# A change to a kernel

A Trainium2 kernel in raw Bass. Each change is traced through the code before it is run; then its result is given, and at the end why.

## The inputs

From the reference program:

~~~python
kernel_name = 'mk_perceiver_d4_seqx_r4_0a58b2'
~~~

The reference program's inputs, by name, type and shape:

~~~text
x: float32 [1, 128, 256]
ctx_768: float32 [1, 12544, 192]
mask_BxS2_bf1: bool [1, 12544]
L0_xattn_Wq: float32 [256, 256]
L0_xattn_Wk: float32 [192, 256]
L0_xattn_Wv: float32 [192, 256]
L0_xattn_Wo: float32 [256, 256]
L0_attn_W_qkv: float32 [768, 256]
L0_attn_b_qkv: float32 [768]
L0_attn_W_out: float32 [256, 256]
L0_attn_b_out: float32 [256]
L0_attn_W_gate: float32 [256, 256]
L0_attn_b_gate: float32 [256]
L0_attn_scale_gain: float32 [11, 16]
L0_attn_W_qscale: float32 [11, 16]
L0_attn_identity_bypass: float32 [16]
L0_ffn_gate_w: float32 [8, 256]
L0_ffn_w_gate: float32 [8, 1024, 256]
L0_ffn_w_up: float32 [8, 1024, 256]
L0_ffn_w_down: float32 [8, 256, 1024]
L1_xattn_Wq: float32 [256, 256]
L1_xattn_bq: float32 [256]
L1_xattn_Wk: float32 [192, 256]
L1_xattn_bk: float32 [256]
L1_xattn_Wv: float32 [192, 256]
L1_xattn_bv: float32 [256]
L1_xattn_Wo: float32 [256, 256]
L1_xattn_bo: float32 [256]
L1_attn_w_qkv: float32 [256, 768]
L1_attn_wo: float32 [256, 256]
L1_attn_lambda_q1: float32 [16]
L1_attn_lambda_q2: float32 [16]
L1_attn_lambda_k1: float32 [16]
L1_attn_lambda_k2: float32 [16]
L1_attn_norm_w: float32 [16, 16]
L1_ffn_router_w: float32 [8, 256]
L1_ffn_w1: float32 [8, 1024, 256]
L1_ffn_b1: float32 [8, 1024]
L1_ffn_w2: float32 [8, 256, 1024]
L1_ffn_b2: float32 [8, 256]
L2_xattn_Wq: float32 [256, 256]
L2_xattn_bq: float32 [256]
L2_xattn_Wk: float32 [192, 256]
L2_xattn_bk: float32 [256]
L2_xattn_Wv: float32 [192, 256]
L2_xattn_bv: float32 [256]
L2_xattn_Wo: float32 [256, 256]
L2_xattn_bo: float32 [256]
L2_attn_wq: float32 [256, 256]
L2_attn_wk: float32 [256, 256]
L2_attn_wv: float32 [256, 256]
L2_attn_wo: float32 [256, 256]
L2_ffn_Ws: float32 [256, 8]
L2_ffn_bs: float32 [8]
L2_ffn_W1: float32 [8, 256, 1024]
L2_ffn_b1: float32 [8, 1024]
L2_ffn_W2: float32 [8, 1024, 256]
L2_ffn_b2: float32 [8, 256]
L3_xattn_Wq: float32 [256, 1024]
L3_xattn_Wk: float32 [192, 1024]
L3_xattn_Wv: float32 [192, 1024]
L3_xattn_Wo: float32 [1024, 256]
L3_xattn_bo: float32 [256]
L3_xattn_q_down: float32 [256, 32]
L3_xattn_q_up: float32 [32, 1024]
L3_xattn_q_alpha: float32 [1]
L3_xattn_k_down: float32 [192, 32]
L3_xattn_k_up: float32 [32, 1024]
L3_xattn_k_alpha: float32 [1]
L3_xattn_v_down: float32 [192, 32]
L3_xattn_v_up: float32 [32, 1024]
L3_xattn_v_alpha: float32 [1]
L3_xattn_o_down: float32 [1024, 32]
L3_xattn_o_up: float32 [32, 256]
L3_xattn_o_alpha: float32 [1]
L3_xattn_Wk_ipa: float32 [192, 1024]
L3_xattn_Wv_ipa: float32 [192, 1024]
L3_attn_w_q: float32 [16, 64, 256]
L3_attn_w_k: float32 [16, 64, 256]
L3_attn_w_v: float32 [16, 64, 256]
L3_attn_w_o: float32 [1024, 256]
L3_ffn_Wg: float32 [256, 8]
L3_ffn_W1: float32 [8, 256, 1024]
L3_ffn_b1: float32 [8, 1024]
L3_ffn_W2: float32 [8, 1024, 256]
L3_ffn_b2: float32 [8, 256]
L3_ffn_Ws1: float32 [256, 1024]
L3_ffn_bs1: float32 [1024]
L3_ffn_Ws2: float32 [1024, 256]
L3_ffn_bs2: float32 [256]
~~~

## The kernel

This version passes the check below. Parts that the changes do not touch are left out, as marked.

~~~python
from contextlib import ExitStack
import numpy as np
import concourse.bass as bass
from concourse import mybir
F32 = mybir.dt.float32
BF16 = mybir.dt.bfloat16
F32R = mybir.dt.float32r
U8 = mybir.dt.uint8
U32 = mybir.dt.uint32
I32 = mybir.dt.int32
ALU = mybir.AluOpType
ACT = mybir.ActivationFunctionType
AX = mybir.AxisListType
T = 128
D = 256
DG = D // 128
H = 16
HD = D // H
C = 192
C1 = C - 128
NK = 12544
CH = 1792
NCH = NK // CH
TPC = CH // 128
# ... lines 25 to 27 left out
VW = HD + 1
SEG = 6 * HD
# ... lines 30 to 32 left out
class Stage:
    def __init__(self, nc, ctx, tag):
        self.nc, self.ctx, self.tag, self.sems = nc, ctx, tag, {}
    def sem(self, name):
        if name not in self.sems:
            self.sems[name] = self.nc.alloc_semaphore(f"{self.tag}_{name}")
        return self.sems[name]
    def sb(self, name, shape, dt=F32):
        return self.ctx.enter_context(self.nc.sbuf_tensor(f"{self.tag}_{name}", shape, dt))
# ... lines 42 to 51 left out
def at_least(eng, sem, value):
    if isinstance(value, int) and value <= 0:
        return
    eng.wait_ge(sem, value)
# ... lines 56 to 62 left out
def dram(ap, offset, pattern):
    return bass.AP(ap.tensor, offset, pattern)
def bank(g, n, lo=0, hi=BANK):
    return g.ps[:, n * BANK + lo:n * BANK + hi]
# ... lines 67 to 83 left out
        last = pe.transpose(bank(g, 7, k * 128, k * 128 + 128), g.xn[:, k * 128:k * 128 + 128], g.ident)
# ... lines 85 to 87 left out
        st = Stage(nc, ctx, "setup")
# ... lines 89 to 117 left out
def project_context(nc, g, a):
    NL = 3
    W = CH // 2
# ... lines 121 to 124 left out
    with ExitStack() as ctx:
        st = Stage(nc, ctx, "proj")
        sem, written = st.sem, g.drain.sem
        mask8, maskf = st.sb("mask8", [128, NK // 128], U8), st.sb("maskf", [128, NK // 128])
        some = st.sb("some", [128, 1])
        drop, drop_bf = st.sb("drop", [128, NK // 128]), st.sb("drop_bf", [128, NK // 128], BF16)
# ... lines 131 to 147 left out
        qparts = spare[:, DG * D + 2 * D:DG * D + 2 * D + 3 * D // 2].bitcast(BF16).rearrange("p (i n) -> p i n", i=3)
# ... lines 149 to 163 left out
        def _(sp):
            def load(i):
# ... lines 166 to 168 left out
                sp.dma_start(raw_a[i % 2][:], a["ctxT"][0:128, keys]).then_inc(sem(f"ctx{i % 2}"), 16)
                for copy in range(2):
                    sp.dma_start(raw_b[i % 2][copy * C1:copy * C1 + C1, :], a["ctxT"][128:C, keys])\
                      .then_inc(sem(f"ctx{i % 2}"), 16)
            def load_weights(l, w, name, landed):
                cols = slice(l * D, l * D + D)
                sp.dma_start(w_a[:, w, cols], a[f"L{l}_xattn_{name}"][0:128, :]).then_inc(landed, 16)
                for copy in range(2):
                    sp.dma_start(w_b[copy * C1:copy * C1 + C1, w, cols], a[f"L{l}_xattn_{name}"][128:C, :])\
                      .then_inc(landed, 16)
            def store_parts(u):
# ... lines 180 to 182 left out
                dst = dram(g.key_parts, ((l * 3) * D + k * 128) * NK + i * W, [[NK, 128], [D * NK, 3], [1, W]])
                sp.dma_start(dst, parts[u % RING][:]).then_inc(written(f"parts_out{u % RING}"), 16)
# ... lines 185 to 188 left out
            for l in range(1, NL):
                for k in range(DG):
                    sp.dma_start(bk[:, l, k:k + 1], dram(a[f"L{l}_xattn_bk"], 128 * k, [[1, 128], [1, 1]]))\
# ... lines 192 to 196 left out
            sp.dma_start(dram(g.mask_row, 0, [[NK // 128, 128], [1, NK // 128]]), drop_bf[:])\
# ... lines 198 to 206 left out
        def _(pe):
            def key_tile(i, n):
# ... lines 209 to 211 left out
                for j, (w, x) in enumerate(((wh_a, high_a), (wh_a, low_a), (wl_a, high_a), (wh_b, both_b), (wl_b, both_b))):
# ... lines 213 to 216 left out
            def value_tile(i, t):
# ... lines 218 to 220 left out
                for j, (x, w) in enumerate(((high_a, wh_a), (high_a, wl_a), (low_a, wh_a), (both_b, wh_b), (both_b, wl_b))):
# ... lines 222 to 234 left out
            for k in range(DG):
                for j in range(DG):
                    last = pe.matmul(bank(g, 4, k * T, k * T + T), wq[:, j, k * 128:k * 128 + 128],
                                     g.xnT[:, j, :], start=(j == 0), stop=(j == DG - 1), skip_group_check=True)
# ... lines 239 to 256 left out
        def _(act):
# ... lines 258 to 263 left out
            def middle(u):
                act.wait_ge(sem("rest"), u + 1)
                act.copy(parts[u % RING][:, 1, :], rest[u % 2][:]).then_inc(sem("middle"), 1)
# ... lines 267 to 274 left out
            def round_key_weights(l):
                cols = slice(l * D, l * D + D)
                act.wait_ge(sem(f"key_weights{l}"), KEY_LOADS[l])
                act.copy(wh_a[:, 0, cols], w_a[:, 0, cols]).then_inc(sem("key_weights_rounded"), 1)
                act.copy(wh_b[:, 0, cols], w_b[:, 0, cols]).then_inc(sem("key_weights_rounded"), 1)
            def round_value_weights():
                act.wait_ge(sem("value_weights"), 16 * 3 * NL)
                act.copy(wh_a[:, 1, :], w_a[:, 1, :]).then_inc(sem("value_weights_rounded"), 1)
                act.copy(wh_b[:, 1, :], w_b[:, 1, :]).then_inc(sem("value_weights_rounded"), 1)
            def store_values(c, l):
                act.wait_ge(sem("values"), TPC * (c + 1))
                dst = dram(g.values, l * g.layer_values + c * 128 * H * TPC * VW,
                           [[H * TPC * VW, 128], [1, H * TPC * VW]])
                src = values[c % 2][:, l * H:l * H + H, :, :].rearrange("p h t e -> p (h t e)")
                act.dma_start(dst, src).then_inc(written(f"values_out{l}_{c % 2}"), 16)
            act.dma_start(mask8[:], a["mask"].rearrange("(p n) -> p n", p=128)).then_inc(sem("mask"), 16)
            act.dma_start(w_a[:, 0, 0:D], a["L0_xattn_Wk"][0:128, :]).then_inc(sem("key_weights0"), 16)
            for copy in range(2):
                act.dma_start(w_b[copy * C1:copy * C1 + C1, 0, 0:D], a["L0_xattn_Wk"][128:C, :])\
# ... lines 294 to 305 left out
            act.wait_ge(sem("qparts"), 1)
            act.dma_start(dram(g.query_parts, 0, [[T, 128], [D * T, 3], [128 * T, DG], [1, T]]),
                          qparts.rearrange("p i (k t) -> p i k t", k=DG)).then_inc(written("query_out"), 16)
# ... lines 309 to 321 left out
        def _(dve):
# ... lines 323 to 349 left out
            def split_query():
                link(dve.tensor_copy(qparts[:, 0, :], q))
                link(dve.tensor_tensor(qrest, q, qparts[:, 0, :], ALU.subtract))
                link(dve.tensor_copy(qparts[:, 1, :], qrest))
                dve.tensor_tensor(qparts[:, 2, :], qrest, qparts[:, 1, :], ALU.subtract).then_inc(sem("qparts"), 1)
# ... lines 355 to 406 left out
        def _(pool):
            norm_gpsimd(pool, g, st)
            for l in range(1, NL):
                cols = slice(l * D, l * D + D)
                for i, (w, high, low) in enumerate(((w_a, wh_a, wl_a), (w_b, wh_b, wl_b))):
# ... lines 412 to 420 left out
    return pool.tensor_tensor(out, in_, g.zeros[:, 0:in_.shape[1]], ALU.add)
def streamed_cross_attention(layer):
    masked, biased = layer == 0, layer > 0
    prepares = layer == 2
    FLOOR = -1e20 if masked else -3.4e38
    FIRST = 1 if masked else 0
# ... lines 427 to 433 stand in the diff
    RING = DEEP * NCH
    LEAD = 9
    NU = H * NCH
    GROUP = 4
    NG = NU * TPC // GROUP
    HELD = 4 * TPC
# ... lines 440 to 446 left out
    def stage(nc, g, a):
        with ExitStack() as ctx:
            st = Stage(nc, ctx, name)
            sem = st.sem
            if masked:
                st.adopt(g.drain)
            if not masked:
# ... lines 454 to 459 stand in the diff
            tops = st.sb("tops", [T, 2, 2 * NCH + 1])
            maxrest = st.sb("maxrest", [T, 1])
            maxparts = [st.sb(f"maxparts{i}", [T, 32], BF16) for i in range(2)]
            max_rows = [st.sb(f"max_rows{i}", [T, 32], BF16) for i in range(2)]
            q_stack = st.sb("q_stack", [128, H, T], BF16)
            keys = st.sb("keys", [128, RING, CH], BF16)
# ... lines 466 to 480 left out
            if prepares:
                n3 = "L3_xattn_"
                k_up, v_up = probs[0:RANK, 0:ID], probs[0:RANK, ID:2 * ID]
                k_downT, v_downT = probs[0:RANK, 2 * ID:2 * ID + C], probs[0:RANK, 2 * ID + C:2 * ID + 2 * C]
                at = 2 * ID + 2 * C
                wk_ipa_a, wv_ipa_a = probs[:, at:at + ID], probs[:, at + ID:at + 2 * ID]
                at += 2 * ID
                wk_ipa_b, wv_ipa_b = probs[0:C1, at:at + ID], probs[0:C1, at + ID:at + 2 * ID]
                at += 2 * ID
                ipa_a, ipa_b = probs[:, at:at + IPA], probs[0:C1, at + IPA:at + 2 * IPA]
                at += 2 * IPA
                rep_a, rep_b = probs[:, at:at + H * IPA], probs[0:C1, at + H * IPA:at + 2 * H * IPA]
            def stack_rows(eng, row):
                src = dram(g.query_parts, QUERY_ROWS[row] * D * T, [[T, HD], [HD * T, H], [1, T]])
                eng.dma_start(q_stack[row:SEG:6, :, :], src).then_inc(sem("stack"), 16)
            def ones_rows(eng, slot, n, landed):
                eng.dma_start(keys[P1:P2, slot:slot + n, :], dram(g.ones_row, 0, [[0, 3], [0, n], [1, CH]]))\
                   .then_inc(landed, 16)
            def mask_rows(eng, slot, landed):
                eng.dma_start(keys[SEG:P1, slot:slot + NCH, :],
                              dram(g.mask_row, 0, [[NK, 1], [CH, NCH], [1, CH]])).then_inc(landed, 16)
# ... lines 502 to 507 left out
            def fill_values(eng, h, c, n):
                slot = h % DEEP * NCH + c
                src = dram(g.values, layer * g.layer_values + (c * 128 * H + h) * TPC * VW,
                           [[H * TPC * VW, 128], [128 * H * TPC * VW, n], [1, TPC * VW]])
                eng.dma_start(values[:, slot:slot + n, :, :].rearrange("p n t e -> p n (t e)"), src)\
                   .then_inc(sem(f"values{h % DEEP}_{c}"), 16)
            @block.sync
            def _(sp):
                def fill_keys(h, c, n):
                    slot, landed = h % DEEP * NCH + c, sem(f"fill{h % DEEP}_{c}" if h > 1 else f"first{h}_{c}")
                    for row, part in enumerate(KEY_ROWS):
                        src = dram(g.key_parts, ((layer * 3 + part) * D + h * HD) * NK + c * CH,
                                   [[NK, HD], [1, n * CH]])
                        dst = keys[row:SEG:6, slot:slot + n, :].rearrange("p n k -> p (n k)")
                        sp.dma_start(dst, src).then_inc(landed, 16)
                if masked:
# ... lines 524 to 533 left out
                    ones_rows(sp, 2 * NCH, NCH, sem("late_rows"))
                    mask_rows(sp, 2 * NCH, sem("late_rows"))
                else:
                    for c, n in PAIRS:
                        fill_keys(0, c, n)
                    for c, n in PAIRS:
# ... lines 540 to 545 stand in the diff
                            if h >= DEEP:
                                sp.wait_ge(sem("scores"), -(-((h - DEEP) * NCH + c + n) * TPC // GROUP))
                            fill_keys(h, c, n)
                        if h > DEEP:
                            sp.wait_ge(sem("sums"), (h - 1 - DEEP) * NCH + c + n)
                        fill_values(sp, h - 1, c, n)
            @block.tensor
            def _(pe):
                if not masked:
# ... lines 555 to 563 left out
                if prepares:
                    pe.wait_ge(sem("low_rank"), 16 * 7)
                    for i in range(IG):
                        pe.matmul(bank(g, 4 + i // 2, i % 2 * C, i % 2 * C + C), k_up[:, i * 128:i * 128 + 128], k_downT,
                                  start=True, stop=True, skip_group_check=True).then_inc(sem("wk_in_psum"), 1)
                    for j in range(2):
                        cols = slice(j * BANK, j * BANK + BANK)
                        pe.matmul(bank(g, j), v_downT[:, 0:128], v_up[:, cols], start=True, stop=True)
# ... lines 572 to 586 stand in the diff
                        last = pe.matmul(top_slot(n)[:, s, :], q_stack[0:P1, h, :],
                                         keys[0:P1, v % RING, key:key + WIN // 2], start=True, stop=True)
                    last.then_inc(sem("top"), 1)
                def scores(k):
                    h = (k * GROUP + GROUP - 1) // (NCH * TPC)
# ... lines 592 to 597 stand in the diff
                    for i in range(GROUP):
                        tile = k * GROUP + i
                        u, key = tile // TPC, tile % TPC * 128
                        last = pe.matmul(score_bank(k)[:, i * 128:i * 128 + 128], keys[0:P2, u % RING, key:key + 128],
                                         q_stack[0:P2, u // NCH, :], start=True, stop=True, skip_group_check=True)
                    last.then_inc(sem("scores"), 1)
                def sums(u):
# ... lines 605 to 613 left out
                    for t in range(first, end):
                        row, at = 32 * (t % 4), (h * NCH * TPC + t) % HELD * 128
                        last = pe.matmul(sum_bank[row:row + VW, :], values[:, (h * NCH + t // TPC) % RING, t % TPC, :],
                                         probs[:, at:at + 128], start=(t < 4), stop=(t >= NCH * TPC - 4),
                                         skip_group_check=True)
                    last.then_inc(sem("sums"), 1)
                def gather(heads):
                    for h in heads:
                        pe.wait_ge(sem("tiles"), h + 1)
                        pe.matmul(gathered[:, h * VW:h * VW + VW], tiles[:, h, :], g.sel[:, 0:VW],
# ... lines 624 to 630 stand in the diff
                        last = pe.matmul(out, wk_ipa_b[:, cols], ipa_b, start=False, stop=True, skip_group_check=True)
                    last.then_inc(sem("k_ipa_in_psum"), 1)
                def ipa_values(j):
                    pe.wait_ge(sem("rep"), 2)
                    cols, out = slice(j * BANK, j * BANK + BANK), bank(g, 5 + j)[0:H * IPA, :]
                    pe.matmul(out, rep_a, wv_ipa_a[:, cols], start=True, stop=False)
                    pe.matmul(out, rep_b, wv_ipa_b[:, cols], start=False, stop=True).then_inc(sem("v_ipa_in_psum"), 1)
                for u in range(-LEAD, NU + 2):
                    v, k = u + LEAD, (u * TPC + GROUP // 2) // GROUP
                    ahead, now = v < NU, 0 <= u < NU
                    if prepares and u == -5:
                        ipa_keys()
                    if prepares and u in (-4, -3):
# ... lines 644 to 646 left out
                        scores(k + 1)
                    if ahead:
                        top(v, 0)
                    if now:
                        scores(k + 2)
                    if ahead:
# ... lines 653 to 658 stand in the diff
                    if 1 <= u <= NU:
                        sums(u - 1)
# ... lines 661 to 668 stand in the diff
                            act.dma_start(dst, a[n3 + name3]).then_inc(sem("low_rank"), 16)
# ... lines 670 to 681 stand in the diff
                        mask_rows(act, p * NCH, sem("mask_rows"))
                    act.wait_ge(sem("stack_zero"), 1)
                    act.dma_start(q_stack[SEG:P1, :, :],
                                  g.ones_bf[0:1, :].unsqueeze(1).to_broadcast([1, H, T]))\
# ... lines 686 to 700 stand in the diff
                        act.wait_ge(sem("v_ipa_in_psum"), j + 1)
                        act.copy(g.v_ipa[:, j * BANK:j * BANK + BANK], bank(g, 5 + j)[0:H * IPA, :])\
                           .then_inc(sem("v_ipa"), 1)
                if masked:
                    for l in range(1, 3):
                        dst = dram(g.values, l * g.layer_values + (NCH - 1) * 128 * H * TPC * VW,
                                   [[H * TPC * VW, 128], [1, H * TPC * VW]])
                        src = g.held[:, l * H:l * H + H, :, :].rearrange("p h t e -> p (h t e)")
                        act.dma_start(dst, src).then_inc(g.drain.sem(f"values_out{l}_0"), 16)
# ... lines 710 to 714 left out
                def copy_tiles(h):
                    act.wait_ge(sem("sums"), NCH * (h + 1))
                    act.copy(tiles[:, h, :], sum_bank).then_inc(sem("tiles"), 1)
# ... lines 718 to 727 left out
                if masked:
                    for l in range(1, 3):
                        values_drained(act, l, (0,))
            @block.gpsimd
            def _(pool):
                link = chain(pool, sem("pool_step"))
# ... lines 734 to 739 stand in the diff
                for i in range(2):
                    link(pool.memset(maxparts[i][:], 1.0))
                def split(h):
                    pool.wait_ge(sem("negmax"), h + 1)
                    at_least(pool, sem("turned"), h - 1)
                    m, n, parts = neg_all[:, h:h + 1], 3 * h, maxparts[h % 2][:, FIRST:FIRST + 3]
# ... lines 746 to 754 left out
                def place(h):
                    pool.wait_ge(sem("turned"), h + 1)
                    for i in range(4):
                        pool.tensor_copy(q_stack[96:100, h, 32 * i:32 * i + 32], max_rows[h % 2][32 * i:32 * i + 4, :])\
                            .then_inc(sem("shifted"), 1)
                        pool.wait_ge(sem("shifted"), 4 * h + i + 1)
                def mask_values():
                    v = g.v_ipa.rearrange("p (h d) -> p h d", h=H)
                    pool.wait_ge(sem("v_ipa"), 2)
                    link(pool.affine_select(out=v, in_=v, compare_op=ALU.is_ge, fill=0.0, base=0,
                                            pattern=[[-IPA, H], [0, DH3]], channel_multiplier=1))
                    link(pool.affine_select(out=v, in_=v, compare_op=ALU.is_ge, fill=0.0, base=IPA - 1,
                                            pattern=[[IPA, H], [0, DH3]], channel_multiplier=-1))
                if prepares:
                    pool.wait_ge(sem("ipa_loads"), 16 * 6)
                    for out, in_, parts in ((rep_a, ipa_a, 128), (rep_b, ipa_b, C1)):
                        pool.tensor_copy(out.rearrange("p (h j) -> p h j", j=IPA),
                                         in_.unsqueeze(1).to_broadcast([parts, H, IPA])).then_inc(sem("rep"), 1)
                for h in range(H):
                    split(h)
                    place(h)
                    if prepares and h == 0:
                        mask_values()
            @block.vector
            def _(dve):
                link = chain(dve, sem("dve_step"))
                if not masked:
# ... lines 782 to 787 left out
                    link(dve.tensor_copy(qparts[:, 0], q[:]))
                    link(dve.tensor_tensor(qrest[:, 0], q[:], qparts[:, 0], ALU.subtract))
                    link(dve.tensor_copy(qparts[:, 1], qrest[:, 0]))
                    dve.tensor_tensor(qparts[:, 2], qrest[:, 0], qparts[:, 1], ALU.subtract).then_inc(sem("qparts"), 1)
                if prepares:
# ... lines 793 to 795 left out
                    for i in range(0, IG, 2):
                        dve.wait_ge(sem("wk_in_psum"), i + 2)
                        wk = g.wkT[:, i:i + 2, :].rearrange("p i c -> p (i c)")
                        dve.scalar_tensor_tensor(out=wk, in0=bank(g, 4 + i // 2, 0, 2 * C), scalar=g.alpha3[:, 1:2], in1=wk,
                                                 op0=ALU.mult, op1=ALU.add).then_inc(sem("wk"), 1)
# ... lines 801 to 834 left out
def stacked_cross_attention(layer, clamped=False):
    masked, biased = layer == 0, layer > 0
    FLOOR = -CLAMP if clamped else -1e20 if masked else -3.4e38
    P1 = SEG + 4 if masked else SEG
    P2 = SEG + 4 if masked else SEG + 3
    name = f"L{layer}_xattn"
    LOADS = 5 if masked else 4
    STACK = 16 * (7 if masked else 6)
    AHEAD = 2
    def stage(nc, g, a):
        with ExitStack() as ctx:
# ... lines 846 to 850 left out
            qparts = st.sb("qparts", [128, 3, DG, T], BF16)
# ... lines 852 to 870 left out
            if masked:
                mask8, maskf = st.sb("mask8", [128, NK // 128], U8), st.sb("maskf", [128, NK // 128])
                some, any_key = st.sb("some", [128, 1]), st.sb("any_key", [128, 1])
                drop, drop_bf = st.sb("drop", [128, NK // 128]), st.sb("drop_bf", [128, NK // 128], BF16)
# ... lines 875 to 882 left out
            def _(sp):
                def fill(c, h):
                    for part, at, copies in ((0, 0, 3), (1, 3, 2), (2, 5, 1)):
                        src = dram(g.key_parts, ((layer * 3 + part) * D + h * HD) * NK + c * CH,
                                   [[NK, HD], [0, copies], [1, CH]])
                        sp.dma_start(keys[at * HD:(at + copies) * HD, h, :], src).then_inc(sem(f"head{h}"), 16)
                    if masked:
                        sp.dma_start(keys[SEG + 3:SEG + 4, h, :], dram(g.mask_row, c * CH, [[CH, 1], [1, CH]]))\
                          .then_inc(sem(f"head{h}"), 16)
                    src = dram(g.values, layer * g.layer_values + (c * (128 * H) + h) * (TPC * VW),
                               [[H * TPC * VW, 128], [1, TPC * VW]])
                    sp.dma_start(values[:, h, :, :].rearrange("p t e -> p (t e)"), src)\
                      .then_inc(sem(f"head{h}"), 16)
                sp.dma_start(wq[:], a[f"{name}_Wq"].rearrange("(k p) n -> p k n", p=128)).then_inc(sem("wq"), 16)
                if biased:
                    for k in range(DG):
                        sp.dma_start(bq[:, k:k + 1], dram(a[f"{name}_bq"], 128 * k, [[1, 128], [1, 1]]))\
                          .then_inc(sem("wq"), 16)
                if masked:
                    sp.dma_start(mask8[:], a["mask"].rearrange("(p n) -> p n", p=128)).then_inc(sem("mask"), 16)
                    sp.wait_ge(sem("drop"), 1)
                    sp.dma_start(dram(g.mask_row, 0, [[NK // 128, 128], [1, NK // 128]]), drop_bf[:])\
                      .then_inc(sem("mask"), 16)
                    sp.wait_ge(sem("mask"), 32)
                sp.dma_start(keys[SEG:SEG + 3, :, :].rearrange("p h (n t) -> p (h n) t", t=128),
# ... lines 908 to 911 left out
                sp.wait_ge(sem("qparts"), 1)
                for part in range(3):
                    sp.dma_start(dram(g.query_parts, part * D * T, [[T, 128], [128 * T, DG], [1, T]]),
                                 qparts[:, part, :, :]).then_inc(sem("qparts_out"), 16)
                sp.wait_ge(sem("qparts_out"), 48)
                for at, copies in ((0, 3), (3, 2), (5, 1)):
                    for part in range(copies):
                        src = dram(g.query_parts, part * D * T, [[T, HD], [HD * T, H], [1, T]])
                        sp.dma_start(q_top[at * HD + part:(at + copies) * HD:copies, :, :], src)\
                          .then_inc(sem("stack"), 16)
                if masked:
                    sp.wait_ge(sem("top_zero"), 1)
                    sp.dma_start(q_top[SEG + 3:SEG + 4, :, :],
                                 g.ones_bf[0:1, :].unsqueeze(1).to_broadcast([1, H, T]))\
                      .then_inc(sem("stack"), 16)
# ... lines 927 to 935 left out
            def _(pe):
# ... lines 937 to 944 left out
                if masked:
# ... lines 946 to 948 left out
                pe.wait_ge(sem("stack"), STACK)
# ... lines 950 to 957 left out
                def turn_max(u, h):
# ... lines 959 to 962 left out
                    pe.transpose(small_bf, maxparts[h % 2][:], g.ident_bf[:]).then_inc(sem("max_turned"), 1)
# ... lines 964 to 967 left out
                def scores(u, h, gr):
# ... lines 969 to 971 left out
                    for t in range(GT):
                        key = (gr * GT + t) * 128
                        last = pe.matmul(score_banks(gr)[:, t * 128:t * 128 + 128],
                                         keys[0:P2, h, key:key + 128], q_shift[0:P2, h, :],
                                         start=True, stop=True, skip_group_check=True)
                    last.then_inc(sem("scores"), 1)
                def sums(u, h, gr):
# ... lines 979 to 981 left out
                    for t in range(GT):
                        tile = gr * GT + t
                        row = 32 * (tile % 4)
                        last = pe.matmul(bank(g, 6, 0, T)[row:row + VW, :], values[:, h, tile, :],
                                         probs[gr][:, t * 128:t * 128 + 128],
                                         start=(tile < 4), stop=(tile >= TPC - 4), skip_group_check=True)
# ... lines 988 to 1029 left out
            def _(act):
# ... lines 1031 to 1034 left out
                def copy_tiles(u):
                    act.wait_ge(sem("sums"), 2 * (u + 1))
                    at_least(act, sem("gathered"), u)
                    act.copy(tiles[:], bank(g, 6, 0, T)).then_inc(sem("tiles"), 1)
# ... lines 1039 to 1041 left out
                def chunk(c, first=False, last=False):
                    for h in range(H):
                        u = c * H + h
                        if clamped and not (last and h == H - 1):
                            act.wait_ge(sem("max_turned"), u + 2)
                            at_least(act, sem("low_in_psum"), u + 1)
                            act.copy(max_rows[:], small_bf).then_inc(sem("max_rows"), 1)
# ... lines 1049 to 1055 left out
                if clamped:
                    act.wait_ge(sem("max_turned"), 1)
                    act.copy(max_rows[:], small_bf).then_inc(sem("max_rows"), 1)
# ... lines 1059 to 1124 left out
            def _(dve):
# ... lines 1126 to 1146 left out
                dve.tensor_copy(qparts[:, 0], q[:]).then_inc(sem("q"), 1)
# ... lines 1148 to 1150 left out
                dve.tensor_tensor(qparts[:, 2], qrest[:, 0], qparts[:, 1], ALU.subtract).then_inc(sem("qparts"), 1)
# ... lines 1152 to 1210 left out
                dve.wait_ge(sem("stack"), STACK)
# ... lines 1212 to 1224 left out
def query_weights(eng, g, a, layer):
    landed = g.ahead[layer].sem("wq")
    eng.dma_start(g.wq[:], a[f"L{layer}_xattn_Wq"].rearrange("(k p) n -> p k n", p=128)).then_inc(landed, 16)
    for k in range(DG):
        eng.dma_start(g.bq[:, k:k + 1], dram(a[f"L{layer}_xattn_bq"], 128 * k, [[1, 128], [1, 1]])).then_inc(landed, 16)
def layer3_weights(eng, g, a):
# ... lines 1231 to 1233 left out
    eng.dma_start(g.wv_b[:], a[n + "Wv"][128:C, :]).then_inc(landed, 16)
# ... lines 1235 to 1238 left out
def finish_cross_attention(layer):
    biased, clipped = layer > 0, layer == 1
    name = f"L{layer}_xattn"
    def stage(nc, g, a):
        with ExitStack() as ctx:
# ... lines 1244 to 1254 left out
            def _(sp):
# ... lines 1256 to 1259 left out
                if clipped:
                    sp.dma_start(wv_a[:], a[f"{name}_Wv"][0:128, :]).then_inc(sem("loads"), 16)
                    sp.dma_start(wv_b[:], a[f"{name}_Wv"][128:C, :]).then_inc(sem("loads"), 16)
# ... lines 1263 to 1314 left out
def clip_guard(nc, g):
    SMALLEST = 104.0
    with ExitStack() as ctx:
        st = Stage(nc, ctx, "clip_guard")
        sem = st.sem
        fits, low_enough = st.sb("fits", [T, H]), st.sb("low_enough", [T, H])
        row = st.sb("row", [T, 1])
        block = st.block()
        @block.vector
        def _(dve):
# ... lines 1325 to 1328 left out
            dve.tensor_reduce(row[:], fits[:], AX.X, ALU.min).then_inc(sem("row"), 1)
# ... lines 1330 to 1332 left out
        def _(pe):
            pe.wait_ge(sem("row"), 1)
            pe.matmul(bank(g, 0, 0, 1), g.ones[:], row[:], start=True, stop=True).then_inc(sem("fitting"), 1)
# ... lines 1336 to 1342 left out
ID = H * DH3
IG = ID // 128
RANK = 32
IPA = 4
CW = C + 1
TW = 2 * C + 2
def wide_buffers(nc, g, ctx):
    def sb(name, shape, dt=F32):
        return ctx.enter_context(nc.sbuf_tensor(f"wide_{name}", shape, dt))
# ... lines 1352 to 1358 left out
def load_chunk(sp, g, a, c, sem):
    keys = slice(c * CH, c * CH + CH)
    sp.dma_start(g.ctx_a[:], a["ctxT"][0:128, keys]).then_inc(sem, 16)
    for copy in range(2):
        sp.dma_start(g.ctx_b[copy * C1:copy * C1 + C1, :], a["ctxT"][128:C, keys]).then_inc(sem, 16)
    src = dram(a["ctx"], c * CH * C, [[C, 128], [128 * C, TPC], [1, C]])
    sp.dma_start(g.tok[:], src).then_inc(sem, 16)
# ... lines 1366 to 1381 left out
def absorbed_queries(nc, g, a):
    n = "L3_xattn_"
    with ExitStack() as ctx:
        st = Stage(nc, ctx, "L3_q")
        sem = st.sem
# ... lines 1387 to 1396 left out
        def _(pe):
# ... lines 1398 to 1419 left out
            for h in range(H):
# ... lines 1421 to 1424 left out
                pe.matmul(out[:, 0:T], wkT[rows, i, 0:128], qT[rows, i, :], start=True, stop=True,
                          skip_group_check=True)
# ... lines 1427 to 1442 left out
        def _(pool):
            norm_gpsimd(pool, g, st)
            pool.memset(g.tokens[:, :, :, C:C + 1].bitcast(F32), 1.0).then_inc(sem("token_ones"), 1)
            pool.memset(g.tokens[:, :, :, C + 1:C + 2].bitcast(F32), 0.0).then_inc(sem("token_ones"), 1)
# ... lines 1447 to 1451 left out
        def _(dve):
# ... lines 1453 to 1462 left out
            for odd in range(2):
                s = bank(g, 3 + odd, 0, IG * IPA).rearrange("p (i j) -> p i j", j=IPA)
                mine = slice(odd, H, 2)
# ... lines 1466 to 1482 left out
            dve.tensor_copy(pT[:], bank(g, 0, 0, T)[0:H * IPA, :]).then_inc(sem("pT"), 1)
# ... lines 1484 to 1486 left out
def absorbed_cross_attention(nc, g, a):
    with ExitStack() as ctx:
        st = Stage(nc, ctx, "L3_units")
        sem = st.sem
# ... lines 1491 to 1551 left out
        def _(act):
# ... lines 1553 to 1562 left out
            def keep_high(u, gr):
                act.wait_ge(sem("turned"), 2 * u + gr + 1)
                at_least(act, sem("sums"), 2 * (u - 1) + gr + 1)
                act.copy(high[gr][:], turned_banks(gr)).then_inc(sem("high"), 1)
# ... lines 1567 to 1586 left out
        def _(dve):
# ... lines 1588 to 1611 left out
            def take(u):
                h, part = u % H, bank(g, 6 + u % 2, 0, TW)
                dve.wait_ge(sem("sums"), 2 * (u + 1))
                dve.wait_ge(sem("factor"), u + 1)
                dve.scalar_tensor_tensor(out=acc[:, h, :], in0=acc[:, h, :], scalar=factor[:, u % 4:u % 4 + 1],
                                         in1=part[:, 0:CW], op0=ALU.mult, op1=ALU.add).then_inc(sem("scaled"), 1)
# ... lines 1618 to 1641 left out
def finish_absorbed(nc, g, a):
    n = "L3_xattn_"
    with ExitStack() as ctx:
        st = Stage(nc, ctx, "L3_out")
        sem = st.sem
# ... lines 1647 to 1656 left out
        def _(sp):
            for dst, src in ((wo[:], a[n + "Wo"].rearrange("(i p) d -> p i d", p=128)),
# ... lines 1659 to 1661 left out
                sp.dma_start(dst, src).then_inc(sem("loads"), 16)
        @block.tensor
        def _(pe):
            pe.wait_ge(sem("o"), 1)
            for h in range(H + 1):
                if h < H:
# ... lines 1668 to 1671 left out
                    pe.transpose(b[0:C1, T:2 * T], o[:, h, 128:C], g.ident).then_inc(sem("oT_in_psum"), 1)
                if h > 0:
# ... lines 1674 to 1678 left out
                    last = pe.matmul(b, oT_b[j % 2][:], g.wv_b[:, cols], start=False, stop=True,
                                     skip_group_check=True)
# ... lines 1681 to 1697 left out
        def _(act):
            for h in range(H):
# ... lines 1700 to 1704 left out
                act.copy(oT_b[h % 2][:], b[0:C1, T:2 * T]).then_inc(sem("oT"), 1)
# ... lines 1706 to 1735 left out
    def __init__(self, st, n, width, lhsT, rhs, value, mask=None):
        self.st, self.n, self.nb, self.width = st, n, n // 4, width
# ... lines 1738 to 1745 left out
        sem, nb = self.st.sem, self.nb
# ... lines 1747 to 1770 left out
        sem = self.st.sem
# ... lines 1772 to 1793 left out
        sem, nb = self.st.sem, self.nb
# ... lines 1795 to 1813 left out
    sem = st.sem
    pe.wait_ge(sem("attn"), 1)
    for k in range(DG):
        last = pe.transpose(bank(g, base, k * 128, k * 128 + 128), src[:, k * 128:k * 128 + 128], g.ident)
# ... lines 1818 to 1820 left out
        last = pe.matmul(bank(g, base + 1, 0, D), srcT[:, k, :], w[:, k, :], start=(k == 0), stop=(k == DG - 1))
    last.then_inc(sem("y"), 1)
def add_projected(dve, g, st, srcT, base):
    sem = st.sem
# ... lines 1825 to 1832 left out
        st = Stage(nc, ctx, "L1_attn")
        sem = st.sem
# ... lines 1835 to 1935 left out
        st = Stage(nc, ctx, "L2_attn")
        sem = st.sem
# ... lines 1938 to 2021 left out
def causal_attention(nc, g, a):
    n = "L3_attn_"
    with ExitStack() as ctx:
        st = Stage(nc, ctx, "L3_attn")
        sem = st.sem
        wq, wk, wv = (st.sb(f"w{i}", [128, DG, ID]) for i in "qkv")
# ... lines 2028 to 2073 left out
        def _(act):
# ... lines 2075 to 2079 left out
            for j in range(2):
                act.copy(v[:, j * BANK:j * BANK + BANK], bank(g, 4 + j)).then_inc(sem("v"), 1)
# ... lines 2082 to 2116 left out
def wavelet_mixing(nc, g, a):
# ... lines 2118 to 2125 left out
    with ExitStack() as ctx:
        st = Stage(nc, ctx, "L0_attn")
        sem = st.sem
# ... lines 2129 to 2135 left out
        weight, part = st.sb("weight", [T, NO, H]), st.sb("part", [T, N2, H])
# ... lines 2137 to 2274 left out
FF = 1024
FG = FF // 128
# ... lines 2277 to 2279 left out
def expert_ffn(layer, router, w1, w2, w_up=None, router_bias=None, b1=None, b2=None, shared=None, picks=None,
# ... lines 2281 to 2284 left out
    LEAD = 1 if w_up else 2
    def stage(nc, g, a):
        with ExitStack() as ctx:
# ... lines 2288 to 2321 left out
            def _(sp):
                def load(e, par, name1, name2, nameup=None, at=None):
                    at = e if at is None else at
                    at_least(sp, sem("inner_in_psum"), 2 * e - 2)
                    for buf, name in ((w1_buf, name1), (up_buf, nameup)):
                        if name:
                            src = dram(a[n + name], at * (D * FF), [[FF, 128], [128 * FF, DG], [1, FF]])
                            sp.dma_start(buf[par][:], src).then_inc(sem(f"w1_{par}"), 16)
                    at_least(sp, sem("back"), 2 * e - 2)
                    src = dram(a[n + name2], at * (D * FF), [[D, 128], [128 * D, FG], [1, D]])
                    sp.dma_start(w2_buf[par][:], src).then_inc(sem(f"w2_{par}"), 16)
# ... lines 2333 to 2451 left out
            def _(dve):
# ... lines 2453 to 2482 left out
                else:
# ... lines 2484 to 2486 left out
                    mine = probs[:].unsqueeze(2).to_broadcast(wide)
# ... lines 2488 to 2550 left out
def gathered_experts(layer, attention, ahead, router, w1, w2, picks, w_up=None, router_bias=None, b1=None, b2=None,
# ... lines 2552 to 2554 left out
    G = 128 // SL
# ... lines 2556 to 2561 left out
    def stage(nc, g, a):
        with ExitStack() as outer:
# ... lines 2564 to 2572 left out
            def load_weights(sp, name, e):
                if name == w2:
                    src = dram(a[n + name], e * (D * FF), [[D, 128], [128 * D, FG], [1, D]])
                    sp.dma_start(w2_of(e).rearrange("p (j d) -> p j d", j=FG), src).then_inc(wst.sem(f"w2_{e}"), 16)
                else:
                    buf = w1_buf if name == w1 else up_buf
                    src = dram(a[n + name], e * (D * FF), [[FF, 128], [128 * FF, DG], [1, FF]])
                    sp.dma_start(buf[:, e, :].rearrange("p (k f) -> p k f", k=DG), src).then_inc(wst.sem(f"w1_{e}"), 16)
# ... lines 2581 to 2594 left out
    def experts(nc, g, wst, router_w, bias, b1_rows, b2_rows, w1_buf, up_buf, w2_of, load_weights):
        with ExitStack() as ctx:
# ... lines 2597 to 2625 left out
            def _(pe):
# ... lines 2627 to 2650 left out
                def inner_products(group, half):
                    mine = range(group * G, group * G + G)
# ... lines 2653 to 2657 left out
                    if b1:
                        pe.wait_ge(sem("owner"), 1)
                        pe.matmul(gate_bank(group, half), owner[:, group * G:group * G + G, :].rearrange("o e s -> o (e s)"),
                                  b1_rows[:, half * HALF:half * HALF + HALF], start=True, stop=False,
                                  skip_group_check=True)
# ... lines 2663 to 2680 left out
                def back(group):
                    mine = range(group * G, group * G + G)
# ... lines 2683 to 2685 left out
                    for j in range(FG):
                        for e in mine:
                            rows = slice(e % G * SL, e % G * SL + SL)
                            last = pe.matmul(bank(g, 4 + group, 0, D)[rows, :], actT[:, group, j, rows],
                                             w2_of(e)[:, j * D:j * D + D], start=(j == 0), stop=(j == FG - 1),
                                             skip_group_check=True)
# ... lines 2692 to 2717 left out
            def _(act):
                act.wait_ge(sem("logits_shifted"), 1)
                act.activation(probs[:], probs[:], ACT.Exp).then_inc(sem("logits_exp"), 1)
                def part(buf, group, half):
# ... lines 2722 to 2763 left out
            def _(dve):
# ... lines 2765 to 2808 left out
                def part(buf, group, half):
# ... lines 2810 to 2850 left out
def build(nc, a, out, stages=None):
    with ExitStack() as ctx:
        g = Shared()
        def sb(name, shape, dt=F32):
            return ctx.enter_context(nc.sbuf_tensor(name, shape, dt))
        g.ps = ctx.enter_context(nc.psum_tensor("psum", [128, 8 * BANK], F32))
# ... lines 2857 to 2861 left out
        g.ident_bf = sb("ident_bf", [128, 128], BF16)
# ... lines 2863 to 2869 left out
        g.key_parts = nc.dram_tensor("key_parts", (3, 3, D, NK), BF16, kind="Internal").ap()
        g.layer_values = H * NCH * 128 * TPC * VW
        g.values = nc.dram_tensor("values_scratch", (3, NCH, 128, H, TPC * VW), F32, kind="Internal").ap()
        g.query_parts = nc.dram_tensor("query_parts", (3, D, T), BF16, kind="Internal").ap()
# ... lines 2874 to 2895 left out
        st = Stage(nc, ctx, "store")
# ... lines 2897 to 2901 left out
def first_cross_attention(nc, g, a):
    with ExitStack() as ctx:
        g.held = ctx.enter_context(nc.sbuf_tensor("held", [128, 3 * H, TPC, VW], F32))
# ... lines 2905 to 2947 left out
~~~

## The check

Each version is built for the chip and then run in the instruction-level simulator with its race detector on. The run must end, and the outputs must be finite and agree with the reference within bounds. A version can fail by a data race, a semaphore race, a deadlock, NaN or inf, wrong values, a read of memory that it has not written, or a refusal by the build. The simulator fills memory that was never written with NaN and refuses most reads of bytes that still belong to an earlier tile.

## Change 1, to the kernel above

~~~diff
--- before.py
+++ after.py
@@ -427,7 +427,8 @@
     P1 = SEG + FIRST
     P2 = P1 + 3
     name = f"L{layer}_xattn"
-    STACK = 16 * (7 if masked else 6)
+    STACK = 16 * 7
+    FOUR = 4
     KEY_ROWS, QUERY_ROWS = (0, 0, 0, 1, 1, 2), (0, 1, 2, 0, 1, 0)
     WIN = CH // 2
     DEEP = 3
@@ -454,6 +455,7 @@
                 st.adopt(g.ahead[layer])
                 if prepares:
                     st.adopt(g.layer3)
+                pick = st.sb("pick", [128, 3, 128 // HD, HD, 6], BF16)
                 q = st.sb("q", [128, DG, T])
                 qrest = st.sb("qrest", [128, 2, DG, T])
                 qparts = st.sb("qparts", [128, 3, DG, T], BF16)
@@ -540,6 +542,11 @@
                         fill_keys(1, c, n)
                         if c == 0:
                             ones_rows(sp, 0, RING, sem("key_rows"))
+                if prepares:
+                    for dst, src in ((ipa_a, a["ctxT"][0:128, NK - IPA:NK]), (ipa_b, a["ctxT"][128:C, NK - IPA:NK]),
+                                     (wk_ipa_a, a[n3 + "Wk_ipa"][0:128, :]), (wk_ipa_b, a[n3 + "Wk_ipa"][128:C, :]),
+                                     (wv_ipa_a, a[n3 + "Wv_ipa"][0:128, :]), (wv_ipa_b, a[n3 + "Wv_ipa"][128:C, :])):
+                        sp.dma_start(dst, src).then_inc(sem("ipa_loads"), 16)
                 for h in range(2, H + 1):
                     for c, n in HALVES:
                         if h < H:
@@ -572,15 +579,33 @@
                         pe.matmul(bank(g, 2 + j)[0:C1, :], v_downT[:, 128:C], v_up[:, cols], start=True, stop=True)\
                           .then_inc(sem("wv_in_psum"), 1)
                     pe.wait_ge(sem("wv"), 4)
-                pe.wait_ge(sem("stack"), STACK)
+                def stack_four(four):
+                    at_least(pe, sem("stack"), four - 2)
+                    for i in range(FOUR):
+                        h = four * FOUR + i
+                        for part in range(3):
+                            last = pe.matmul(bank(g, 4 + four % 3, i * T, i * T + T)[0:SEG, :],
+                                             pick[:, part, h % 8, :, :].rearrange("p d r -> p (d r)"),
+                                             qparts[:, part, h // 8, :], start=(part == 0), stop=(part == 2),
+                                             skip_group_check=True)
+                    last.then_inc(sem("stack_in_psum"), 1)
                 if masked:
+                    pe.wait_ge(sem("stack"), STACK)
                     pe.wait_ge(sem("mask_rows"), 32)
+                else:
+                    pe.wait_ge(sem("qparts"), 1)
+                    pe.wait_ge(sem("pick"), 6)
+                    if prepares:
+                        pe.wait_ge(sem("wk"), 4)
+                    stack_four(0)
                 def top(v, w):
                     h, c, n = v // NCH, v % NCH, 2 * v + w
                     if masked and w == 0 and v == 2 * NCH:
                         pe.wait_ge(sem("late_rows"), 32)
                     if w == 0 and c in dict(groups(h)):
                         pe.wait_ge(sem(f"fill{h % DEEP}_{c}" if h > 1 else f"first{h}_{c}"), 96 * fills(h))
+                    if not masked and w == 0 and v % (FOUR * NCH) == 0:
+                        pe.wait_ge(sem("stack"), h // FOUR + 1)
                     at_least(pe, sem("maxed"), n - 1)
                     for s in range(2):
                         key = w * WIN + s * (WIN // 2)
@@ -592,6 +617,8 @@
                     pe.wait_ge(sem("shifted"), 4 * (h + 1))
                     if k == 0:
                         pe.wait_ge(sem("key_rows"), 16)
+                        if not masked:
+                            pe.wait_ge(sem("stack"), FOUR)
                         if prepares:
                             pe.wait_ge(sem("v_ipa"), 2)
                     at_least(pe, sem("probs"), k - 2)
@@ -624,7 +651,7 @@
                                   start=True, stop=True, skip_group_check=True).then_inc(sem("gathered"), 1)
                 def ipa_keys():
                     pe.wait_ge(sem("ipa_loads"), 16 * 6)
-                    pe.wait_ge(sem("wk"), 4)
+                    pe.wait_ge(sem("stack"), FOUR)
                     for i in range(IG):
                         cols, out = slice(i * 128, i * 128 + 128), bank(g, 4, i * IPA, i * IPA + IPA)
                         pe.matmul(out, wk_ipa_a[:, cols], ipa_a, start=True, stop=False, skip_group_check=True)
@@ -653,6 +680,8 @@
                         top(v, 1)
                     if now and u % 2 == 0:
                         scores(k + 3)
+                    if not masked and 1 <= u + LEAD < FOUR:
+                        stack_four(u + LEAD)
                     if u == NU - 2:
                         pe.wait_ge(sem("maxed"), 2 * NU)
                         gather(range(H - 2))
@@ -661,8 +690,14 @@
                 gather(range(H - 2, H))
             @block.scalar
             def _(act):
+                def keep_stack(four):
+                    act.wait_ge(sem("stack_in_psum"), four + 1)
+                    act.copy(q_stack[0:SEG, four * FOUR:four * FOUR + FOUR, :].rearrange("p h t -> p (h t)"),
+                             bank(g, 4 + four % 3)[0:SEG, :]).then_inc(sem("stack"), 1)
                 if masked:
                     act.wait_ge(g.drain.sem("query_out"), 16)
+                    for row in range(6):
+                        stack_rows(act, row)
                 else:
                     if prepares:
                         for dst, name3 in ((k_downT, "k_down_T"), (k_up, "k_up"), (v_downT, "v_down_T"), (v_up, "v_up")):
@@ -670,12 +705,7 @@
                         for i, which in enumerate("qkv"):
                             act.dma_start(g.alpha3[:, i:i + 1], row_view(a[f"{n3}{which}_alpha"], 0, 1))\
                                .then_inc(sem("low_rank"), 16)
-                    act.wait_ge(sem("qparts"), 1)
-                    act.dma_start(dram(g.query_parts, 0, [[T, 128], [D * T, 3], [128 * T, DG], [1, T]]), qparts[:])\
-                       .then_inc(sem("qparts_out"), 16)
-                    act.wait_ge(sem("qparts_out"), 16)
-                for row in range(6):
-                    stack_rows(act, row)
+                    keep_stack(0)
                 if masked:
                     act.wait_ge(g.drain.sem("mask_out"), 16)
                     for p in range(2):
@@ -686,15 +716,11 @@
                        .then_inc(sem("stack"), 16)
                     parts_drained(act)
                     values_drained(act, 0, range(2))
-                else:
-                    act.wait_ge(sem("stack"), STACK)
                 for c, n in HALVES:
                     fill_values(act, 0, c, n)
+                for four in range(1, 1 if masked else FOUR):
+                    keep_stack(four)
                 if prepares:
-                    for dst, src in ((ipa_a, a["ctxT"][0:128, NK - IPA:NK]), (ipa_b, a["ctxT"][128:C, NK - IPA:NK]),
-                                     (wk_ipa_a, a[n3 + "Wk_ipa"][0:128, :]), (wk_ipa_b, a[n3 + "Wk_ipa"][128:C, :]),
-                                     (wv_ipa_a, a[n3 + "Wv_ipa"][0:128, :]), (wv_ipa_b, a[n3 + "Wv_ipa"][128:C, :])):
-                        act.dma_start(dst, src).then_inc(sem("ipa_loads"), 16)
                     act.wait_ge(sem("k_ipa_in_psum"), 1)
                     act.copy(g.k_ipa[:].rearrange("p i j -> p (i j)"), bank(g, 4, 0, IG * IPA)).then_inc(sem("k_ipa"), 1)
                     for j in range(2):
@@ -734,6 +760,11 @@
                 if not masked:
                     norm_gpsimd(pool, g, st)
                     pool.wait_ge(sem("rstd"), 1)
+                    pool.memset(pick[:], 0.0).then_inc(sem("pick_zero"), 1)
+                    pool.wait_ge(sem("pick_zero"), 1)
+                    mine = g.ident_bf[:].rearrange("p (h d) -> p h d", d=HD)
+                    for row, part in enumerate(QUERY_ROWS):
+                        pool.tensor_copy(pick[:, part, :, :, row], mine).then_inc(sem("pick"), 1)
                 if masked:
                     pool.memset(q_stack[96:128, :, :], 0.0).then_inc(sem("stack_zero"), 1)
                     pool.wait_ge(sem("stack_zero"), 1)
~~~

### Trace

1. The diff, in order.
   - `STACK` becomes 112 and `FOUR = 4` is added.
   - New SBUF `pick` [128, 3, 8, 16, 6] BF16, for unmasked layers.
   - The six `ipa_loads` DMAs move from the scalar queue to sync.
   - PE gains `stack_four` (banks 4, 5, 6; `stack_in_psum`), and its waits on `stack`, `qparts`, `pick` and `wk` change.
   - `top`, `scores` at k == 0 and `ipa_keys` get `stack` waits. The unit loop calls `stack_four(1..3)`.
   - Scalar gains `keep_stack`. The DRAM trip through `query_parts` and its waits go for unmasked layers.
   - GpSimd fills `pick` (`pick_zero`, `pick`).

2. Does `pick` select the right rows? H = 16, D = 256, HD = 16 and SEG = 96. `mine` is `ident_bf` as [p, 8, 16], so `pick[p, part, e, d, row]` is 1 where p = 16e + d and `QUERY_ROWS[row] == part`. The lhsT columns run as d*6 + row. For h = 0, output row 6d + row holds part `QUERY_ROWS[row]` of dim d. For h = 9, `h % 8` = 1 and `h // 8` = 1 give partitions 16 to 31 of the second half, which is dim 144 + d. For h = 15, partitions 112 to 127 of the second half. The old DMA wrote `q_stack[row:SEG:6, :, :]`, so dim d sat at partition row + 6d with the same parts. Each output row sums one BF16 value times 1 and zeros in FP32, and the copy back to BF16 is exact. The values match.

3. Is every byte of `pick` written before the first read? `pool.memset(pick[:], 0.0)` is followed by a wait on `pick_zero`, then six copies each add 1 to `pick`. PE waits for `pick` at 6. The six copies write disjoint elements, since each has its own `row`, and none reads another's output, so the Trainium skill's caution that Q7 cores run ahead between Pool instructions does not bite. `qparts` is covered by `pe.wait_ge(sem("qparts"), 1)`, raised by the last DVE split behind the linked earlier ones. All operands are SBUF for GpSimd and none is PSUM.

4. PSUM flags in `stack_four`. i = 0..3 use columns 0, 128, 256, 384 up to 512, exactly one bank. For each i, parts 0, 1, 2 run in a row with start only on part 0. The Trainium skill's page on PSUM says `first_mm` clears written bits over the whole bank, not data; that hurts only a group still open. Head i finishes before head i + 1 starts, so the sums stand. The lhsT has 96 columns and the output is partitions 0 to 95.

5. Bank reuse among the four groups. four = 0, 1, 2, 3 use banks 4, 5, 6, 4. The guard `at_least(pe, sem("stack"), four - 2)` is 1 for four = 3, so the copy of group 0 out of bank 4 has ended. Scalar reads bank 4 only after `stack_in_psum` reaches 1, bank 5 after 2, bank 6 after 3, and bank 4 again after 4. Each increment sits on the last matmul of its group, and matmuls complete in program order by the skill's tensor-engine page. No conflict here.

6. Earlier users of banks 4 to 6. In layer 2 the `wk` products fill banks 4 to 7 and DVE reads them; PE now waits `wk` at 4 before `stack_four(0)`, moved up from `ipa_keys`. Does that earlier wait stall? DVE raises `qparts` and then works on `wk` behind `wk_in_psum`, which PE has issued by then. The query product's own bank lines are left out, but q is read out of PSUM before it is split, and `qparts` follows the split.

7. Later users. `ipa_keys` writes bank 4 at u = -5 and now waits `stack` at 4. `ipa_values` writes banks 5 and 6 behind it on PE. `scores(0)` waits `stack` at 4 for unmasked layers, and `probs` at k - 2 implies three score banks. The definitions of `score_bank` and `top_slot` are left out; scores being gated on all four copies is what protects any overlap there. `top` with two slots of two halves runs while banks 4 to 6 are used at u = -8, -7, -6. The `wk`, `wv` and `ipa` code leaves banks 0 to 3 for it, though this cannot be read directly.

8. Reads of `q_stack`. `top` with v = 0 waits `stack` at 1; v = 28 (h = 4) waits 2; v = 56 waits 3; v = 84 waits 4. Heads 0 to 3 are in the first copy, 4 to 7 in the second, and so on. Group copies touch heads four*4 to four*4 + 3 only, so copies 1 to 3 are disjoint from the reads of heads 0 to 3. GpSimd's `place` writes partitions 96 to 99, the copies 0 to 95. P1 is 96 when unmasked, so `top` reads no unwritten row.

9. Can the queues block each other? Scalar: DMA issues, `keep_stack(0)`, value loads for head 0, then `keep_stack(1..3)`, then the `k_ipa_in_psum` wait. PE: `stack_four(0)`, unit u = -9 (tops wait `stack` 1), then groups 1, 2, 3 at `u + LEAD` = 1, 2, 3, then `ipa_keys` at u = -5. Each scalar wait is met by an earlier PE instruction and the reverse. `wv` at 4 must come from an engine other than scalar before `keep_stack(0)`; the printed scalar code raises no `wv`, and the DVE lines around it are left out. No cycle is visible.

10. `ipa_loads` on sync. Destinations are column ranges of `probs` apart from the low-rank ones. Did the removed scalar wait on `STACK` guard them? It waited for DMAs into `q_stack`, which touch no `probs` bytes. PE and GpSimd still wait for 96 = 6 × 16. Exponentials write `probs` only after scores, gated by `v_ipa`. The sync loads precede any blocking wait of the h loop. The head-0 value loads, also freed from that wait, go to `values`, which is not read before its own `values` semaphores.

11. Masked layer: `stack` gets six rows plus the ones row, 7 × 16 = 112, equal to `STACK`. The wait stays on PE under `if masked`. The range `range(1, 1)` runs no `keep_stack`. `query_parts` is still written in projection and drained.

12. Space: `pick` takes 3*8*16*6*2 = 4608 bytes per partition. The first layer carries `held`, 3*16*14*17*4 = 45696 bytes, which the unmasked layers show no sign of holding; the total cannot be formed from the printed lines.

13. Weighing: no fault was found. The riskiest new access is PE reusing bank 4 for group 3 and then for `ipa_keys`. It is closed by `at_least(pe, sem("stack"), four - 2)` and `pe.wait_ge(sem("stack"), FOUR)`. The forecast is a pass, with space and unseen bank definitions as the leftover risk.

Verdict before the run: it passes the check (chance of passing: 85 in 100).

### Result

The version passed the check. It also gave the right result on a Trainium2 chip.

## Why change 1 passed

A near version failed with a data race:

~~~text
PsumBankConflict: PSUM bank conflict (core 0): PE WRITE(psum) and the earlier Activation READ(psum) both use PSUM bank 4, partitions 0-31, and nothing orders them: the earlier instruction is Activation instruction #668 and engine PE is only synchronized with Activation instructions through #663.
Prior Instruction I-17110 : ACT TensorCopy wait:S[L1_xattn_stack_in_psum]>=4 out=[dt.bfloat16@L1_xattn_q_stack_set+1536:[[2048, 96], [1, 512]]] in=[dt.float32@psum_set+2048:[[4096, 96], [1, 512]]]  update:S[L1_xattn_stack]++1
[cut]
~~~

From that version to this one:

~~~diff
--- before.py
+++ after.py
@@ -618,4 +618,6 @@
                     if k == 0:
                         pe.wait_ge(sem("key_rows"), 16)
+                        if not masked:
+                            pe.wait_ge(sem("stack"), FOUR)
                         if prepares:
                             pe.wait_ge(sem("v_ipa"), 2)
~~~

The riskiest point is the first `scores` writes against `keep_stack(3)`, the scalar copy of group 3 out of bank 4. `stack_four(three)` goes to `bank(g, 4 + four % 3)`, so groups 0 to 3 use banks 4, 5, 6, 4. `scores(0)` on PE waits for `shifted`, `key_rows` and, with the added lines, `pe.wait_ge(sem("stack"), FOUR)`. That needs all four scalar copies, each of which adds 1 when it ends.

The near version lacks exactly those two lines. Its message blames a PE write and the Activation read waiting on `stack_in_psum`>=4, with input at offset 2048 FP32, which is bank 4. That is `keep_stack(3)` in layer 1. PE was ordered only through Activation #663, before #668. The writer is not named; it is likely `scores`, whose `score_bank` lines are left out. `shifted` comes from GpSimd and says nothing about the later scalar copies. In layer 1 `ipa_keys`, which also waits `stack` at `FOUR`, is never called, and `top` first waits for 4 at v = 84, far after the first scores.

The rule comes from the message, and a skill page agrees: two engines on one PSUM bank and quadrant must be ordered, even for a read against a write. The passing version ran right on the chip; the near version on a chip is not run.

The trace in hindsight. The forecast was right. Step 7 decided it: "scores being gated on all four copies is what protects any overlap there", the wait whose removal races. Step 13 put the main risk on group 3 and `ipa_keys`; `ipa_keys` is called only if `prepares`, in layer 2, while the race stood in layer 1.

One false step: 7, "The `wk`, `wv` and `ipa` code leaves banks 0 to 3 for it". The `wv` products write `bank(g, j)` and `bank(g, 2 + j)` for j = 0, 1, so banks 0 to 3; `pe.wait_ge(sem("wv"), 4)` stands before `top`.

Steps 6, 7, 9 and 12 rested on left-out lines: the query product's bank, `score_bank` and `top_slot`, the source of `wv`, and the space total. The pass settles the doubts on space, deadlock and unseen banks for the simulator; the chip run gave right values.

To carry over. When scratch matmul groups are added to PSUM banks that a later phase writes, check that the first writer of that phase waits for the last evacuating copy in every layer variant, not only in the one with an extra stage that happens to wait.
